# A change to a kernel

A Trainium2 kernel in Tile. Each change is traced through the code before it is run; then its result is given, and at the end why.

## The inputs

From the reference program:

~~~python
kernel_name = 'mk_conv_seq_d2_conv_nchw512_ba0c9a'
def setup_inputs(seed: int = 0):
    np.random.seed(seed)
    _w = jnp.asarray
    def _rec_inputs():
        import jax
        import jax.numpy as jnp
        _gk = jax.random.key(seed)
        x = -0.0003929 + 0.9999 * jax.random.normal(jax.random.fold_in(_gk, 1), (8, 512, 64, 64), jnp.float32)
        return x
    x = _rec_inputs()
    def _L0_conv_setup():
        import jax, jax.numpy as jnp
        import numpy as np
        B, C, H, W = (8, 512, 64, 64)
        K = 8
        def conv1x1(x, w, b):
            return jnp.einsum('bchw,oc->bohw', x, w) + b[None, :, None, None]
        def maxpool2x2(x):
            b, c, h, w = x.shape
            return x.reshape(b, c, h // 2, 2, w // 2, 2).max(axis=(3, 5))
        key = jax.random.key(seed)
        ks = jax.random.split(key, 9)
        Cqk, Cv = (C // K, C // 2)
        sc = lambda fan_in: 1.0 / np.sqrt(fan_in)
        return {'x': jax.random.normal(ks[0], (B, C, H, W), jnp.float32), 'Wf': jax.random.normal(ks[1], (Cqk, C), jnp.float32) * sc(C), 'bf': jnp.zeros((Cqk,), jnp.float32), 'Wg': jax.random.normal(ks[2], (Cqk, C), jnp.float32) * sc(C), 'bg': jnp.zeros((Cqk,), jnp.float32), 'Wh': jax.random.normal(ks[3], (Cv, C), jnp.float32) * sc(C), 'bh': jnp.zeros((Cv,), jnp.float32), 'Wv': jax.random.normal(ks[4], (C, Cv), jnp.float32) * sc(Cv), 'bv': jnp.zeros((C,), jnp.float32), 'gamma': jnp.float32(0.5)}
    _L0_conv_all = _L0_conv_setup()
    _L0_conv_in = {k: v for k, v in _L0_conv_all.items() if k in ('Wf', 'bf', 'Wg', 'bg', 'Wh', 'bh', 'Wv', 'bv', 'gamma', )}
    del _L0_conv_all
    def _L1_conv_setup():
        import jax, jax.numpy as jnp
        import numpy as np
        PARAM = 10.0
        EPS = 1e-10
        def delu(x):
            return PARAM * jax.nn.relu(x) + jnp.exp(PARAM * jnp.minimum(x, 0.0))
        key = jax.random.key(seed)
        ks = jax.random.split(key, 8)
        B, C, H, W = (8, 512, 64, 64)
        d = C // 8
        x = jax.random.normal(ks[0], (B, C, H, W), dtype=jnp.float32)
        wq = jax.random.normal(ks[1], (d, C), dtype=jnp.float32) * 0.02
        bq = jnp.zeros((d,), dtype=jnp.float32)
        wk = jax.random.normal(ks[2], (d, C), dtype=jnp.float32) * 0.02
        bk = jnp.zeros((d,), dtype=jnp.float32)
        wv = jax.random.normal(ks[3], (C, C), dtype=jnp.float32) * 0.02
        bv = jnp.zeros((C,), dtype=jnp.float32)
        gamma = jnp.zeros((1,), dtype=jnp.float32) + 0.5
        return {'x': x, 'wq': wq, 'bq': bq, 'wk': wk, 'bk': bk, 'wv': wv, 'bv': bv, 'gamma': gamma}
    _L1_conv_all = _L1_conv_setup()
    _L1_conv_in = {k: v for k, v in _L1_conv_all.items() if k in ('wq', 'bq', 'wk', 'bk', 'wv', 'bv', 'gamma', )}
    del _L1_conv_all
    return {
        "x": x,
        "L0_conv_Wf": _L0_conv_in["Wf"],
        "L0_conv_bf": _L0_conv_in["bf"],
        "L0_conv_Wg": _L0_conv_in["Wg"],
        "L0_conv_bg": _L0_conv_in["bg"],
        "L0_conv_Wh": _L0_conv_in["Wh"],
        "L0_conv_bh": _L0_conv_in["bh"],
        "L0_conv_Wv": _L0_conv_in["Wv"],
        "L0_conv_bv": _L0_conv_in["bv"],
        "L0_conv_gamma": _L0_conv_in["gamma"],
        "L1_conv_wq": _L1_conv_in["wq"],
        "L1_conv_bq": _L1_conv_in["bq"],
        "L1_conv_wk": _L1_conv_in["wk"],
        "L1_conv_bk": _L1_conv_in["bk"],
        "L1_conv_wv": _L1_conv_in["wv"],
        "L1_conv_bv": _L1_conv_in["bv"],
        "L1_conv_gamma": _L1_conv_in["gamma"],
    }
~~~

## The kernel

This version passes the check below. Parts that the changes do not touch are left out, as marked.

~~~python
from contextlib import ExitStack
import concourse.bass as bass
import concourse.tile as tile
from concourse import mybir
from concourse._compat import with_exitstack
from concourse.masks import make_identity
F32 = mybir.dt.float32
AF = mybir.ActivationFunctionType
ALU = mybir.AluOpType
AX = mybir.AxisListType
PARAM = 10.0
EPS = 1e-10
# ... lines 13 to 38 left out
):
# ... lines 40 to 44 left out
    KT = C // P
    VT = CV // P
    NCHUNK = N // CH
    M = N // 4
    MT = M // P
    NT = CH // P
    TOTAL = B * NCHUNK
# ... lines 52 to 153 left out
    def run(ctx, general):
# ... lines 155 to 159 left out
        work1 = ctx.enter_context(tc.tile_pool(name="work1", bufs=1))
# ... lines 161 to 166 left out
        psum = ctx.enter_context(tc.tile_pool(name="psum", bufs=1, space=bass.MemoryType.PSUM))
        ring = {"next": 0, "of": (0, 8), "steady": False}
        def bank(name, tag=None):
            if tag is None:
                first, n = ring["of"]
                tag = f"m{first + ring['next'] % n}"
# ... lines 173 to 214 left out
        def waits(s):
            return TOTAL - NCHUNK <= s < TOTAL - 1
        def load_b(s):
            b, j = divmod(s, NCHUNK)
            if waits(s - 1) and s % 2:
# ... lines 220 to 273 left out
        def a_conv(a):
            b, j = divmod(a, NCHUNK)
            v, slots, chains, acc, todo = {}, {}, {}, {}, []
            def at(t, fn, *args):
                todo.append((t, fn, args))
# ... lines 279 to 295 left out
            def sums(first, last):
                for i, (to_, x, y, op) in enumerate(B_SUMS[first:last]):
                    e = nc.vector if s_early and first == 0 else nc.gpsimd
# ... lines 299 to 371 left out
            if s_early:
                zeroth[a] = todo[0]
                first = [todo[1]] + [x for x in todo if x[1] in (first_20, first_01, first_11_21)]
                first += [x for x in todo if x[1] is product and x[2][0] in (1, 3, 8, 14, 17, 2, 4)]
                first += todo[-3:]
                todo[:] = [x for x in todo if x not in first][1:]
                firsts[a] = sorted(first, key=lambda x: x[0])
# ... lines 379 to 438 left out
        def across(s):
# ... lines 440 to 448 left out
        def along(s, first, last):
            for to_, of in moved[s][first:last]:
# ... lines 451 to 740 left out
        def flip_x(s, k):
            if s not in flipped:
                flipped[s] = work1.tile([P, NT, CH], F32, tag="xf", name=f"xf_{s}")
# ... lines 744 to 930 left out
        def place_whole(s, tag):
# ... lines 932 to 961 left out
                u.rearrange("p (i d) -> p i d", d=D), r.unsqueeze(2).to_broadcast([P, 2 * NT, D])
            )
            sp = late[pair] = bank(f"sp_{pair}")
            for t in range(NT):
                nc.tensor.transpose(sp[:, bass.ts(t, P)], u[:, bass.ts(t, P)], ident)
        def scale(pair):
            nc.vector.tensor_tensor(qq[pair], qq[pair], late[pair], ALU.mult)
        def finish_last(pair, k):
            b, jp = divmod(pair, NCHUNK // 2)
            for e in range(2):
                pa = bank(f"pa_{pair}_{k}_{e}")
                hf = half(1 - e)
                nc.tensor.matmul(
                    pa, st[b]["kv"][hf, bass.ts(k, P)], qq[pair][hf, :], start=True, stop=True
                )
                x = x_last[2 * pair + e][k]
                if k < KT - 1:
                    nc.vector.tensor_tensor(x, x, pa, ALU.add)
                else:
                    y = scratch(f"y_{pair}_{e}")
                    nc.scalar.copy(y, pa)
                    nc.gpsimd.tensor_tensor(x, x, y, ALU.add)
        def store_last(pair, h):
            for s in (2 * pair, 2 * pair + 1):
                b, j = divmod(s, NCHUNK)
                for t, k, n in stored[s]:
                    if n == KT:
                        t, k, n = t[:, bass.ts(h, KT // 2), :], h * KT // 2, KT // 2
                    if k // (KT // 2) == h:
                        nc.sync.dma_start(out=outr[b, :, k : k + n, bass.ts(j, CH)], in_=t)
        def step(s):
            here, after = 0 <= s < TOTAL, 0 <= s + 1 < TOTAL
            a = s + LEAD
            b, j = divmod(s, NCHUNK)
            b_c = b - 1
            c_here = 0 <= b_c < B
            pair = (b_c * NCHUNK + j) // 2
            work = []
            ring["of"] = (0, 4) if s < 0 else (3, 5) if here else (0, 8)
            ring["steady"] = here and a < TOTAL
            def at(t, fn, *args):
                work.append((t, len(work), fn, args))
            if here and s <= TOTAL - NCHUNK:
                at(0.0 if a <= TOTAL else 0.5, load_b, s)
            if TOTAL - NCHUNK <= s < TOTAL - 1:
                at(24.9, load_b, s + 1)
            if 0 <= a and a + 2 < LEAD:
                at(0.0, load_a, a + 2)
            if LEAD <= a + 1 < TOTAL:
                at(32.15, load_a, a + 1)
            if c_here and here and j == 0:
                at(0.6, load_wv1, b_c)
            if here:
                ts = {
                    1: (0.0, None), 2: (1.7, 4.0), 3: (3.45, None), 6: (8.8, 10.7), 7: (10.5, 12.4),
                    4: (12.2, 14.1), 5: (13.85, 17.7),
                } if a <= TOTAL else {
                    1: (0.0, None), 2: (1.7, 4.0), 3: (3.9, None), 6: (14.4, 16.1), 7: (16.2, 17.9),
                    4: (17.9, 19.7), 5: (19.6, 22.5),
                }
                if s == 0:
                    ts.update({6: (4.0, 4.5), 7: (4.1, 4.6), 4: (4.2, 4.7), 5: (4.3, 4.8)})
                attend(s, at, ts)
                if not (a <= TOTAL and s):
                    at(-0.6, sums_of_e, s, 3)
                at(5.6 if a <= TOTAL and s else 0.3, sums_of_e, s, 4)
                if a <= TOTAL and s:
                    at(-0.1, sums_of_e, s, 2)
            if 0 <= s - 1 < TOTAL:
                late_k = waits(s - 1)
                if late_k:
                    at(21.3, features, s - 1)
                    at(24.75, features_exp, s - 1)
                    at(26.2, features_sum, s - 1)
                    at(26.25, copy_q, s - 1)
                elif here:
                    at(11.95 if a <= TOTAL else 0.1, copy_q, s - 1)
                else:
                    at(-0.5, features_exp, s - 1)
                    at(-0.4, features_sum, s - 1)
# ... lines 1042 to 1053 stand in the diff
                at(5.7 if a < TOTAL else 0.2, start_kb, b_c)
                if a < TOTAL:
                    turn_G(b_c, at, (18.65, 18.75, 38.7))
                else:
                    turn_G_now(b_c, at, 19.5)
                if a >= TOTAL:
                    make_KV(b_c, at, 21.4, 24.2, 24.2)
            if s == TOTAL - NCHUNK:
                at(8.0, late["out"])
            if c_here and here and j == 1 and a <= TOTAL:
                make_KV(b_c, at, 5.5, 5.55, 6.0)
            if c_here and here and j == 0:
                normalize(pair, at, 14.2 if a < TOTAL else 12.65, 15.95 if a < TOTAL else 13.7, 35.9 if a < TOTAL else 38.6)
            if c_here and here and j % 2 == 1 and j < NCHUNK - 1:
                normalize(pair + 1, at, 14.2 if a <= TOTAL else 12.65, 15.95 if a < TOTAL else 22.6 if a <= TOTAL else 13.7, 35.9 if a < TOTAL else 38.6)
            if c_here and here and j % 2 == 1:
                cover = a == TOTAL
                t = 21.4 if cover else 9.2 if a > TOTAL else 8.0 if j == 1 else 3.6
                finish(pair, (0, 1), at, t, 24.9 if cover else 22.6 if a >= TOTAL else 8.15 if j == 1 else 3.75)
                finish(pair, (2, 3), at, 32.4 if cover else t + 0.1, None if cover else 22.7 if a >= TOTAL else 8.206)
            if 0 <= a < TOTAL:
                if a + 2 < LEAD - 1:
                    a_conv(a + 2)
                    at(30.7, *zeroth[a + 2][1:2], *zeroth[a + 2][2])
                if a >= LEAD - 1:
                    a_conv(a)
                for t, fn, args in firsts.pop(a + 1, []) + convs.pop(a):
                    at(t, fn, *args)
                if here:
                    at(37.65, store_f, a)
                if 0 < a <= LEAD:
                    at(5.0, store_f, a - 1)
            if 0 <= s + 2 < TOTAL and s >= -1:
                at(10.0, load_f, s + 2)
            if s == -2:
                at(20.0, load_f, 0)
            if 0 <= a - 1 < TOTAL:
                early = a == NCHUNK
                if early:
                    at(29.2, a_turn, a - 1)
                else:
                    if ("pool", a - 1) in late:
                        at(6.9, late["pool", a - 1])
                    at(6.95 if here else 18.5, flip_v, a - 1)
                    at(7.0 if here else 18.7, move_v, a - 1)
                    at(22.0 if here else 20.0, join_v, a - 1)
                if a % NCHUNK == 0:
                    at(29.25 if early else 31.3, sums_of_v, (a - 1) // NCHUNK)
            if s == -2:
                at(34.3, weigh_two, 0, 0)
                at(34.4, weigh_two, 0, 2)
            if s == -1:
                for m in (2, 4, 6, 8):
                    at(17.0, sum_of_e, 0, m)
            if after:
                n = s + 1
                if here:
                    at(5.7, weigh_two, n, 0)
                    at(7.5, weigh_two, n, 2)
                    for m, t in ((2, 9.3), (4, 10.6), (6, 11.8), (8, 13.1)):
                        at(t, sum_of_e, n, m)
                if not here:
                    t, t_invert = 23.3, 23.31
                elif s == 0:
                    t, t_invert = 20.5, 20.6
                elif a == TOTAL:
                    t, t_invert = 21.2, 22.6
                elif a > TOTAL and s % 2 == 0:
                    t, t_invert = 19.55, 19.6
                elif a > TOTAL:
                    t, t_invert = 17.95, 18.0
                else:
                    t, t_invert = 14.1, 15.9
                at(t, total, n)
                at(t_invert, invert, n)
                if n < 1:
                    at(26.3, spread_now, n)
                elif by_quarters(n):
                    at(t_invert + 0.01, spread_inverses, n)
                if not general:
                    at(19.0 if t_invert == 15.9 and a < TOTAL else 26.0 if t_invert > 22 else 21.5, look, n)
                ts = {0: (28.3, 28.29, 33.5, 33.52), 1: (29.35, 29.4, 31.7, 31.8)}
                for i, t in zip((1, 0, 3, 2), ts.get(n, (36.6, 24.72, 29.2, 27.0) if a < TOTAL and c_here and j % 2 else (36.6, 24.0, 29.2, 25.2) if a < TOTAL else (24.3, 26.0, 27.3, 29.2))):
                    at(t, normalize_block, n, i // 2, i % 2)
                at(36.606 if a < TOTAL and n else 33.6, sums_of_e, n, 1)
                if a < TOTAL and n:
                    at(36.605, sums_of_e, n, 3)
                if not (a < TOTAL and n):
                    at(36.0, sums_of_e, n, 2)
            if here:
                project(s, at, *((20.9, 31.15) if a < TOTAL else (24.8, 37.6)))
                if not waits(s):
                    at(33.0 if a < TOTAL else 35.0, features, s)
                    if s < TOTAL - 1:
                        at(36.6 if a < TOTAL else 37.2, features_exp, s)
# ... lines 1149 to 1160 stand in the diff
                at(0.1, load_late)
            if not general and -7 <= s < -1:
                at(8.22, prepare_late, s + 7)
            first = TOTAL - NCHUNK
            if s == TOTAL - 4:
                at(30.0, load_wv1, B - 1)
# ... lines 1167 to 1173 stand in the diff
                at(36.9, place_half, first + 4, "T2", "T4")
            if s == TOTAL:
                pairs = [first // 2 + i for i in range(NCHUNK // 2)]
                x_last[s - 1] = [x_b[s - 1][:, k, :] for k in range(KT)]
                stored[s - 1] = [(x_b[s - 1], 0, KT)]
                at(-0.45, copy_x, s - 1)
                at(0.1, turn_k, s - 1)
                at(0.2, start_kb, B - 1)
                gather(s - 1, at, 0.25, 0.35)
                at(0.4, divisors, pairs[0])
                turn_G_now(B - 1, at, 0.5)
                at(0.6, divisors, pairs[1])
                at(0.7, invert_divisors, 0)
                make_KV(B - 1, at, 0.9, 1.2, 1.2)
                at(1.0, spread, pairs[0])
                at(1.1, divisors, pairs[2])
                at(1.15, spread, pairs[1])
                at(1.25, divisors, pairs[3])
                at(1.3, scale, pairs[0])
                at(1.4, scale, pairs[1])
                at(1.6, invert_divisors, 1)
                for i, p in enumerate(pairs):
                    for k in range(KT):
                        at(7.0 + 4 * i + k, finish_last, p, k)
                    if i < 2:
                        at(8.6 + i, spread, pairs[i + 2])
                        at(10.5 + i, scale, pairs[i + 2])
                    for h in range(2):
                        at(8.5 + 4 * i + 2 * h, store_last, p, h)
            for _, _, fn, args in sorted(work, key=lambda w: w[:2]):
                fn(*args)
        if not general:
            busy = bank("busy")[:, 0:P]
            for _ in range(18):
                nc.tensor.matmul(busy, ones, ones, start=True, stop=True)
            weights = product_weights(w_fg, w_h, work1.tile([P, 2, P * 4], F32, tag="T1", name="spare").rearrange("p i n -> p (i n)").rearrange("p (i n) -> p i n", n=P))
        load_a(0)
        load_a(1)
        for a in range(2):
            if not general:
                next(weights)
                a_direct(a)
                continue
            a_conv(a)
            _, fn, args = zeroth[a]
            fn(*args)
        for _, fn, args in firsts.pop(0, []):
            fn(*args)
        for s in range(-LEAD, TOTAL + 1):
            step(s)
    ENGINES = {
        mybir.EngineType.PE, mybir.EngineType.DVE, mybir.EngineType.Activation,
        mybir.EngineType.Pool, mybir.EngineType.SP,
    }
    with ExitStack() as stack, tc.manual_schedule(engines=ENGINES):
        run(stack, general=False)
    least = const.tile([P, 1], F32, name="least")
    good = const.tile([P, 2 * TOTAL], F32, name="good")
    nc.vector.tensor_scalar(good, chk.rearrange("p c s -> p (c s)"), SAFE, None, ALU.is_lt)
    nc.vector.tensor_reduce(least, good, AX.X, ALU.min)
    with tc.tile_pool(name="row", bufs=1, space=bass.MemoryType.PSUM) as last:
        row = last.tile([1, P], F32, name="row")
        nc.tensor.transpose(row, least, ident)
        nc.vector.tensor_reduce(least[0:1], row, AX.X, ALU.min)
    bad = const.tile([1, 1], mybir.dt.int32, name="bad")
    nc.vector.tensor_scalar(bad, least[0:1], 0.5, None, ALU.is_lt)
    again = nc.values_load(bad, min_val=0, max_val=1, skip_runtime_bounds_check_because="0 or 1")
    with tc.If(again > 0):
        with ExitStack() as stack, tc.manual_schedule(engines=ENGINES):
            run(stack, general=True)
_TURNED = ["L0_conv_Wf", "L0_conv_Wg", "L0_conv_Wh", "L0_conv_Wv", "L1_conv_wq", "L1_conv_wk", "L1_conv_wv"]
_INS = [
    "x", "L0_conv_Wf", "L0_conv_bf", "L0_conv_Wg", "L0_conv_bg", "L0_conv_Wh", "L0_conv_bh",
    "L0_conv_Wv", "L0_conv_bv", "L0_conv_gamma", "L1_conv_wq", "L1_conv_bq", "L1_conv_wk",
    "L1_conv_bk", "L1_conv_wv", "L1_conv_bv", "L1_conv_gamma",
]
_OUT = ((8, 512, 64, 64), "float32")
def kernel(**inputs):
    import numpy as _np
    import concourse.bacc as _bacc
# ... lines 1254 to 1273 left out
~~~

## The check

Each version is built for the chip and then run in the instruction-level simulator with its race detector on. The run must end, and the outputs must be finite and agree with the reference within bounds. A version can fail by a data race, a semaphore race, a deadlock, NaN or inf, wrong values, a read of memory that it has not written, or a refusal by the build. The simulator fills memory that was never written with NaN and refuses most reads of bytes that still belong to an earlier tile. Tile gives a tile its slot at its first write; tiles of one tag take their slots in the order in which the code first writes them, while other ready work may be reordered; a deadlock over slots is found when the kernel is built. The race detector takes semaphore waits and drains, with what follows from them, as order. Queue order serves between TensorE's matmuls and transposes, except in the row-tile case below; on another engine it does not order a compute instruction's write after an earlier compute instruction's read, whatever the distance. It also counts as data races, when nothing orders them, two engines on one PSUM bank and 32-partition quadrant, reads included; two matmuls from different row tiles of one tiling mode into one bank and quadrant; and two Pool instructions in which different Q7 cores both read or both write the same 16 partitions, the cores being counted from each operand's start partition. A wait on an engine's compute instruction covers its earlier compute instructions. Most reads of SBUF or PSUM bytes last written under another tensor's name are refused, padding included.

## Change 1, to the kernel above

~~~diff
--- before.py
+++ after.py
@@ -1042,12 +1042,17 @@
                     at(-0.39, copy_q, s - 1)
                 if late_k:
                     at(29.3, turn_k, s - 1)
+                    for k in range(KT):
+                        at(4.5 + 0.01 * k, flip_x, s - 1, k)
+                    at(4.6, across, s - 1)
+                    at(15.0, along, s - 1, 0, 2 * NT)
                 elif here and a <= TOTAL:
                     at(12.45, move_k, s - 1)
                     for i, t in enumerate((0.3, 0.31, 0.32, 0.33, 1.8, 1.81, 12.0, 12.01)):
                         at(t, along, s - 1, i, i + 1)
                 elif here:
                     at(3.6, move_k, s - 1)
+                    at(3.7, along, s - 1, 0, 2 * NT)
                 if here:
                     gather(s - 1, at, *((30.9, 32.6) if late_k else (14.3, 16.6) if a <= TOTAL else (12.6, 13.5)))
             if c_here and here and j == 0:
@@ -1149,12 +1154,10 @@
                         at(36.65 if a < TOTAL else 37.3, features_sum, s)
                         at(36.66 if a < TOTAL else 37.4, flip_k, s)
                 if s < TOTAL - 1:
-                    t = 36.5 if a < TOTAL else 36.1
-                    for k in range(KT):
-                        at(t + 0.01 * k, flip_x, s, k)
-                    at(t + 0.05, across, s)
-                    if a >= TOTAL:
-                        at(t + 0.06, along, s, 0, 2 * NT)
+                    if not waits(s):
+                        for k in range(KT):
+                            at(36.5 + 0.01 * k, flip_x, s, k)
+                        at(36.55, across, s)
                 else:
                     at(40.4, turn_x, s)
             if not general and s == -LEAD:
@@ -1167,7 +1170,7 @@
             if s == TOTAL - 2:
                 at(37.3, place_first, first)
             if s == TOTAL - 1:
-                at(0.7, place_whole, first + 1, "xf")
+                at(15.1, place_whole, first + 1, "xf")
                 at(5.0, place_rest, first + 2)
                 at(22.0, place_half, first + 3, "T1", "T3")
                 at(22.1, place_two, first + 5)
~~~

### Trace

1. The hunks, in order.
 - Hunk 1: in the `late_k` branch of `step(s)`, it adds four `flip_x(s-1, k)` at 4.5 to 4.53, `across(s-1)` at 4.6 and `along(s-1, 0, 2*NT)` at 15.0. The last `elif here` branch gains `along(s-1, 0, 2*NT)` at 3.7. Touched: tag "xf" of `work1` (bufs=1), `x_b[s-1]`, `flipped`, `moved`.
 - Hunk 2: in step s, the flip and `across` now run only when `not waits(s)`, always at 36.5 and 36.55. The same-step `along` for `a >= TOTAL` is gone.
 - Hunk 3: `place_whole(first+1, "xf")` moves from 0.7 to 15.1 of step TOTAL-1.

2. Numbers. B = 8. CH is defined in lines left out; [P, NT, CH] tiles and banks of 512 fp32 columns fit CH = 512, giving NCHUNK = 8, TOTAL = 64, NT = 4, first = 56. `waits(s)` holds for 56..62. LEAD is also unprinted; `early = a == NCHUNK` together with `spread_now` for n < 1 suggests about 9, which puts `a == TOTAL` near s = 55. The coverage below is checked without relying on that value.

3. Is every chunk flipped, moved across and moved along exactly once? For s <= 55, `waits(s)` is false, so flip and `across` run in step s. `along(s)` then comes in step s+1. There `late_k = waits(s)` is false, and one of two branches runs: with `a <= TOTAL`, the eight single pieces; with `a > TOTAL`, the new 3.7 call with 0..8. The old same-step `along` fired for `a >= TOTAL` in step s, which means `a > TOTAL` in step s+1: exactly the set that the new call takes. The pieces number 8 = 2*NT both ways, so nothing is lost or doubled for any LEAD.

4. For s = 56..62: step s skips the flip, and steps 57..63 have `late_k` true and do flip, `across` and `along` of s-1. In step 57 that is chunk 56; in step 60, chunk 59; in step 63, chunk 62. Chunk 63 keeps `turn_x` through the `else` of `if s < TOTAL - 1`; in step 64, `waits(63)` is false and `here` is false, so neither branch touches it. Each chunk has one treatment.

5. Consumer order. `gather(s-1)` stands at 30.9 in late steps and at 12.6 in step 56. The flips at 4.5, `across` at 4.6 and `along` at 15.0 precede 30.9; `along(55)` at 3.7 precedes 12.6. `turn_k` at 29.3 is on the k side. The work list is sorted by time, so `moved[s]` is filled at 4.6 before `along` indexes it at 15.0, and in step 55 at 36.55 before step 56. No lookup precedes its creation.

6. Does `x_b[s]` survive into step s+1 at 4.5? `load_b(s+1)` is at 24.9 of step s. Previously `flip_x(s)` read at 36.1 of step s, already after that load, so the two tiles were already required to coexist. The next load, `load_b(s+2)`, is at 24.9 of step s+1, after 4.5. Trips: 57 flips chunk 56 at 4.5, then loads 58 at 24.9; 58 flips 57, then loads 59; 62 flips 61, then loads 63; 63 flips 62 and loads nothing. With two places alternating, as `waits(s - 1) and s % 2` suggests, each slot's last flip precedes its refill in program order, and no cycle arises.

7. In step 56, `load_b(56)` at 0.5 comes after `flip_x(55)` at 36.5 of step 55, while `along(55)` at 3.7 comes after the load. Could `along` need `x_b[55]`? It walks `moved[s]`, built by `across`. The steady path does its load at 0.0 and its pieces from 0.3 to 12.01, the same relation, so `along` works from the flipped data and not from the slot being refilled.

8. Could x change between the old and new reading times? `project(s, at, 24.8, 37.6)` has a second time that now falls before the flip of waiting chunks, where it used to fall after. Its body is left out. `features` ran at 35.0 and the flip at 36.1 in the old tail, and in the steady part 31.15 precedes both. If 37.6 altered x in place, the steady flip at 36.5 would see altered x and the old tail flip unaltered x, and both could not give right values. So x is not altered there in a way that matters.

9. Tag "xf", one slot. First writes in order: xf_55 at step 55 36.5; xf_56 at step 57 4.5; and so on to xf_62 at step 63 4.5; then the tile of `place_whole` at 15.1. Readers of xf_55 end with `along` at 3.7 of step 56. Readers of xf_62 end with `along` at 15.0 of step 63. Had `place_whole` stayed at 0.7, the flip at 4.5 would have waited on a tile read in step 64, a deadlock; 15.1 closes that. No printed line writes "xf" afterwards: `turn_x(63)` at 40.4 already came after `place_whole`.

10. The other placements. `place_first(56)` at 37.3 of step 62 and `place_rest(58)` at 5.0 of step 63 used to follow all flips and moves; now flip and `across` of 62 come after the first, and `along` of 62 after both. Their tags are in lines left out. `place_half` at 22.0 and 36.9 and `place_two` at 22.1 still come after 15.0. The destination of `across` must be alive until `gather(62)` at 30.9 in both versions. The remaining exposure is a tile that `across` or `along` uses and whose tag a place shares. No printed line shows one besides "xf".

11. Engines and operands. No new instruction kind appears; the same helpers run with the same shapes. Tile generates the waits for the moved accesses. On Pool, reordered neighbours that read the same partitions through different cores would count as a race when nothing orders them; the engine of `along` and its offsets are unprinted, so nothing printed supports such a finding. The helpers take no PSUM bank in the printed part of `flip_x`, so the ring order is not shown to change.

12. The previous reader of the `across` destination, `gather(s-2)` at 30.9/32.6 in step s-1, precedes `across(s-1)` at 4.6 of step s. For chunk 56 it is `gather(55)` at 12.6 of step 56, also earlier. That slot closes without a cycle.

13. Weighing: coverage, consumers, `x_b` lifetime and the "xf" sequence agree. The riskiest new access is `flip_x(62)` writing "xf" in step 63, closed by `at(15.1, place_whole, first + 1, "xf")`. What remains is a slot deadlock through the hidden tags of `place_first` or `place_rest`, or a Pool pairing. The forecast is a pass.

Verdict before the run: it passes the check (chance of passing: 77 in 100).

### Result

The version passed the check. It also gave the right result on a Trainium2 chip.

## Why change 1 passed

A near version deadlocked:

~~~text
DeadlockException: Deadlock detected!
Tile xf_62_19327 (needed by I-19328, InstStreamTranspose from kernel.py::744) is waiting for a slot of tag 'xf' of pool 'work1' (bufs=1); all of that tag's slots are held by x1_57_19310.
Tile N1_63_19425 (needed by I-19426, InstMatmult from kernel.py::659) is waiting for a slot of tag 'm1' of pool 'psum' (bufs=1); all of that tag's slots are held by M4_63_19393.
If the tiles on a line above must be live at the same time, raise bufs= for their tag or give some of them another tag.
  line 1273, in kernel: with tile.TileContext(nc) as tc:
~~~

From that version to this one:

~~~diff
--- before.py
+++ after.py
@@ -1171,5 +1171,5 @@
                 at(37.3, place_first, first)
             if s == TOTAL - 1:
-                at(0.7, place_whole, first + 1, "xf")
+                at(15.1, place_whole, first + 1, "xf")
                 at(5.0, place_rest, first + 2)
                 at(22.0, place_half, first + 3, "T1", "T3")
~~~

Tag "xf" of `work1` has one slot (`bufs=1`), and the change moves the late flips across a line that also claims it. Before, `flip_x(62)` was issued at 36.1 and later of step 62, ahead of `place_whole` at 0.7 of step 63. Now `waits(62)` defers it to 4.5 of step 63.

The near version left `at(0.7, place_whole, first + 1, "xf")`. The work list is sorted by time, so `x1_57` (first + 1 = 57) took the slot before `xf_62`. Its message shows that: `xf_62_19327`, needed by an `InstStreamTranspose`, waits while `x1_57_19310` holds the slot. Likely `x1_57` is read again only by `finish_last` and `store_last` of pair 28 in step 64, whose inputs need chunk 62's gathered data; the body of `place_whole` is not printed. The `m1` line, with `N1_63` waiting on `M4_63`, is likely a consequence.

At 15.1 `place_whole` follows `along` at 15.0, so every flip of 56 to 62 has had the slot, and `across` and `along` of chunk 62 are issued first. The deciding rule, that tiles of one tag are first written in code order, comes with the check; the code gives the times and the message names the holder.

The trace in hindsight. Step 9 decided it: it lists the first writes of "xf" and predicts the near version's deadlock at 0.7. One false step: step 8 says, of the waiting chunks' flip, "`features` ran at 35.0 and the flip at 36.1 in the old tail"; for chunks 56 to 62 `waits(s)` skips that line, and `features` runs at 21.3 of the next step. Its conclusion does not need this. LEAD near 9 in step 2, two alternating places in step 6, what `along` reads in steps 7 and 9, the tags in step 10 and the engine of `along` in step 11 rested on left-out lines. The pass settles that hidden tags give no deadlock and the simulator found no Pool race; the chip run gave the right result.

To carry over. When a change delays the first write of a tile in a one-slot tag, list every other first write of that tag in the new issue order, and check that a long-lived tile taking the slot still comes after the delayed tile's last reader.
